# A change to a kernel

A Trainium2 kernel in raw Bass. Each change is traced through the code before it is run; then its result is given, and at the end why.

## The inputs

From the reference program:

~~~python
kernel_name = 'mk_decoder_postln_d1_seqx_r8_9a57c4'
~~~

The reference program's inputs, by name, type and shape:

~~~text
x: float32 [2, 256, 512]
ctx_4096: float32 [2, 512, 512]
L0_attn_ln_w: float32 [512]
L0_attn_ln_b: float32 [512]
L0_attn_Wq: float32 [512, 512]
L0_attn_Wk: float32 [128, 512]
L0_attn_Wv: float32 [128, 512]
L0_attn_Wo: float32 [512, 512]
L0_xattn_x1_scale: float32 [1]
L0_xattn_x1_zp: float32 [1]
L0_xattn_x2_scale: float32 [1]
L0_xattn_x2_zp: float32 [1]
L0_ffn_gate_qweight: int32 [64, 1376]
L0_ffn_gate_scales: float32 [4, 1376]
L0_ffn_gate_qzeros: int32 [4, 172]
L0_ffn_gate_g_idx: int32 [512]
L0_ffn_up_qweight: int32 [64, 1376]
L0_ffn_up_scales: float32 [4, 1376]
L0_ffn_up_qzeros: int32 [4, 172]
L0_ffn_up_g_idx: int32 [512]
L0_ffn_down_qweight: int32 [172, 512]
L0_ffn_down_scales: float32 [10, 512]
L0_ffn_down_qzeros: int32 [10, 64]
L0_ffn_down_g_idx: int32 [1376]
~~~

## The kernel

This version passes the check below. Parts that the changes do not touch are left out, as marked.

~~~python
from contextlib import ExitStack
import concourse.bass as bass
from concourse import mybir
F32, BF16, FP16, I32 = mybir.dt.float32, mybir.dt.bfloat16, mybir.dt.float16, mybir.dt.int32
ALU, ACT, AX = mybir.AluOpType, mybir.ActivationFunctionType, mybir.AxisListType
P = 128
B, S, D = 2, 256, 512
TILES = B * S // P
TPB = S // P
DC = D // P
HEADS, KV, DH = 32, 8, 16
REP = HEADS // KV
QKC = (HEADS + KV) * DH // P
WQ, WK, WV = 0, HEADS * DH, (HEADS + KV) * DH
WALL = (HEADS + 2 * KV) * DH
SET = 8
SETS = HEADS // SET
PAIRS = SET // 2
KROWS = 4 * DH + 2
INTER = 1376
FC = -(-INTER // P)
GU, GD = D // P, INTER // P
MAGIC = 12582912.0
QB = 127.0
LN_EPS = 1e-5
ACT_MIN = 1e-5
PIECES = [(0, 512), (512, 512), (1024, INTER - 1024)]
def fwidth(j):
    return min(P, INTER - j * P)
def down_rows(j):
    if j < 8:
        return j, 8
    if j < 10:
        return 1024 + (j - 8), 2
    return 1280, 1
def gather_units():
    return [("gu", (m, c, p)) for p in range(len(PIECES)) for m in (1, 0) for c in range(DC)] + \
           [("down", j) for j in range(FC)]
def post_steps(b):
    return [(k, b) for k in ("attn_max", "attn_round", "attn_T", "attn_proj", "attn_ln", "ln_T", "ctx_mm", "ctx_ln", "x2_T")]
LEAD = 6
SLOTS = B * SETS * PAIRS
DOWN_EARLY = 5
DOWN_CUTS = [(0, 4), (4, 8), (8, FC)]
def spread(steps, first, last):
    return [(first + n * (last - first) // len(steps), step) for n, step in enumerate(steps)]
def W(n):
    return [("warm", n)] if n else []
def make_plan():
    plan = [("const", 0), ("wsum", 0), ("ln1", 0), ("xqT", 0), ("xqT", 1), ("wscale", 0), ("ln1", 1), ("xqT", 2), ("xqT", 3),
            ("weights", 0), ("rowscale", 0), ("rowscale", 1), ("indices", 0)]
# ... lines 52 to 61 left out
    def max_steps(first, last):
        out = []
        for kind, (s, q, pair) in maxima[first:last]:
            out.append((kind, (s, q, pair)))
            if pair == PAIRS - 1:
                out.append(("max_end", (s, q)))
                if q == TPB - 1:
                    out.append(("maxT", s))
        return out
    extra = {z: [] for z in range(SLOTS + 1)}
    gather = gather_units()
    gu, down = gather[:6 * 4], gather[6 * 4:]
    half = SLOTS // B
    for z, step in spread(gu, 0, half) + spread(post_steps(0), half + 2, half + 9) + spread(down[:DOWN_EARLY], half, SLOTS):
        extra[z].append(step)
    ffn = [("ffn", (0, j)) for j in range(FC)]
    for z, step in spread(ffn[:6], half + 10, SLOTS):
        extra[z].append(step)
    ffn = ffn[6:]
    down = down[DOWN_EARLY:]
    lead = max_steps(0, 2 * LEAD)
    plan += lead[:3] + [("onehots", 0)] + lead[3:6] + [("split_end", 0)] + lead[6:9] + ctx[:1] + lead[9:12] + ctx[1:2] + lead[12:] + ctx[2:3]
    ctx = ctx[3:]
    for z in range(SLOTS):
        ms = max_steps(2 * (z + LEAD), 2 * (z + LEAD) + 2)
        plan += ms[:1] + [("st", (z // 2, z % 2))] + ms[1:]
        e = list(extra[z])
        plan += e[:1]
        if z % 2 == 0 and z >= 2:
            plan += [("pv", z // 2 - 1)]
        if z % PAIRS == 1 and z > PAIRS:
# ... lines 93 to 101 left out
    fill = ffn + down[:2] + [("down_mm", (0, 0, c)) for c in range(2)] + down[2:4] + [("down_mm", (0, 0, 2)), ("down_out", (0, 0))] + \
        [("down_mm", (0, 1, c)) for c in range(3)] + [("down_out", (0, 1))]
    fill = ffn[:] + [down[0], down[1], down[2], down[3], down[4], down[5]]
    for u in range(TPB):
        fill += [("down_mm", (0, u, c)) for c in range(3)] + [("down_out", (0, u))]
    for n, step in enumerate(post):
# ... lines 108 to 110 left out
    for u in range(TPB):
        plan += [("down_mm", (1, u, c)) for c in range(3)]
    plan += [("down_out", (1, u)) for u in range(TPB)]
    return plan
def decoder_layer(nc, x, ctx, wT, woT, ln_w, ln_b, qscal, gidx, sc_all, zq_all, qg, qu, qd, cst, shifts, out):
    plan = make_plan()
    with ExitStack() as stack:
        def sb(name, shape, dt):
            return stack.enter_context(nc.sbuf_tensor(name, shape, dt))
        def sem(name):
            return stack.enter_context(nc.semaphore(name))
        state = sb("state", [P, TILES, D], F32)
        gb = sb("gb", [P, 2, D], F32)
        attn = gb
        tmp = sb("tmp", [P, TPB, 2, D], F32)
# ... lines 126 to 144 left out
        corr = sb("corr", [P, B, D], F32)
# ... lines 146 to 163 left out
        rowT = sb("rowT", [P, DC, B * S], BF16)
# ... lines 165 to 169 left out
        ones16 = sb("ones16", [P, P], BF16)
# ... lines 171 to 173 left out
        shift = sb("shift", [P, 3], I32)
        maxT = sb("maxT", [2 * SET, 2, S], FP16)
        small = sb("small", [P, 64], F32)
        stats = sb("stats", [P, TPB, 8], F32)
        mv = sb("mv", [P, TPB, 4], F32)
        rstd = sb("rstd", [P, TPB], F32)
        amax = sb("amax", [P, TPB, 4], F32)
        row_s = sb("row_s", [P, TILES, 4], F32)
        mrow = sb("mrow", [P, TPB, 2, SET], F32)
        mhalf = sb("mhalf", [P, TPB, 2, SET], FP16)
        recip = sb("recip", [P, 2, 2, PAIRS], F32)
        scal = sb("scal", [P, 4], F32)
        gate_act = trig
        diag = probs_flat[:, 0:TILES * P].rearrange("p (u t) -> p u t", u=TILES)
        w_abs = probs_flat[:, DC * D:2 * DC * D].rearrange("p (c n) -> p c n", c=DC)
        def tmp16(u):
            return tmp[:, u, 0, 0:D // 2].bitcast(BF16)
        magic = small[:, 0:1]
        half_neg = small[:, 1:2]
        top, mid = small[:, 2:3], small[:, 3:4]
        inv_n = small[:, 4:8]
        wsum = small[:, 8:12]
        wmean = small[:, 12:16]
        wscale = small[:, 16:20]
        k_fold = small[:, 20:21]
        inv_s = small[:, 24:26]
        off1, off2, ss = small[:, 26:27], small[:, 27:28], small[:, 28:29]
        ss_off1, ss_off2, ss_off12 = small[:, 29:30], small[:, 30:31], small[:, 31:32]
        r_term = small[:, 32:36]
        st_bank = stack.enter_context(nc.psum_tensor("st_bank", [P, 4, 512], F32))
        dve_bank = [stack.enter_context(nc.psum_tensor(f"dve_bank{i}", [P, 512], F32)) for i in range(2)]
        pv_bank = stack.enter_context(nc.psum_tensor("pv_bank", [P, 512], F32))
        act_bank = stack.enter_context(nc.psum_tensor("act_bank", [P, 512], F32))
        in_x, in_w, in_wo, in_gb, in_cst, in_s = [sem(f"in_x{b}") for b in range(B)], sem("in_w"), sem("in_wo"), sem("in_gb"), sem("in_cst"), sem("in_s")
        in_ctx, in_q, in_sc, in_qd, in_trig = [sem(f"in_ctx{b}") for b in range(B)], sem("in_q"), sem("in_sc"), sem("in_qd"), sem("in_trig")
        dve_step = sem("dve_step")
# ... lines 210 to 212 left out
        bank_full, bank_free = sem("bank_full"), sem("bank_free")
        abank_full, abank_done = sem("abank_full"), sem("abank_done")
# ... lines 215 to 217 left out
        var_ready, rstd_ready = sem("var_ready"), sem("rstd_ready")
        norm_ready, scaled_ready = sem("norm_ready"), sem("scaled_ready")
        diag_ready, vscale_ready = sem("diag_ready"), sem("vscale_ready")
        rowq_ready = sem("rowq_ready")
# ... lines 222 to 228 left out
        attn_ready = sem("attn_ready")
        onehotT_ready, srows_ready = sem("onehotT_ready"), sem("srows_ready")
        wgu_ready, wd_ready = sem("wgu_ready"), sem("wd_ready")
        x2_ready = sem("x2_ready")
        tanh_ready, h_ready = sem("tanh_ready"), sem("h_ready")
        turned_ready, high_ready = sem("turned_ready"), sem("high_ready")
        s_split, s_rest_ready = sem("s_split"), sem("s_rest_ready")
# ... lines 236 to 240 left out
        scratch = nc.dram_tensor("qk_scratch", [B, QKC + 1, P, 2, S], FP16, kind="Internal").ap()
        units = gather_units()
        qk_steps = [i for kind, i in plan if kind == "qk"]
        st_items, n = {}, 0
        for kind, i in plan:
            if kind in ("st", "ffn", "gu", "down"):
                st_items[kind, i] = n
                n += 1
        def wait_taken(eng, item):
            eng.wait_ge(pair_free[item % 2], item // 2 + 1)
        def wait_exp(eng, n, part):
            wait_taken(eng, st_items["st", (n, part)])
        block = stack.enter_context(nc.Block())
        taken = {}
        n = 0
        for kind, i in plan:
# ... lines 257 to 260 left out
        def unit_size(unit):
            kind, i = unit
            return (P, PIECES[i[2]][1]) if kind == "gu" else (fwidth(i), D)
        class Ring:
            def __init__(self, slots):
                self.n, self.slots = 0, slots
            def fill(self, eng, free):
                if self.n >= self.slots:
                    eng.wait_ge(free, self.n - self.slots + 1)
                self.n += 1
                return (self.n - 1) % self.slots
            def take(self, eng, full):
                self.n += 1
                eng.wait_ge(full, self.n)
                return (self.n - 1) % self.slots
        class Pairs:
            def __init__(self):
                self.n = 0
            def fill(self, pe):
                if self.n >= 2:
                    pe.wait_ge(pair_free[self.n % 2], self.n // 2)
                self.n += 1
                return (self.n - 1) % 2
            def take(self, eng=None):
                self.n += 1
                if eng is not None:
                    eng.wait_ge(pair_full, self.n)
                return (self.n - 1) % 2
        @block.sync
        def _(sp):
            xt = x.rearrange("b (u p) d -> p (b u) d", p=P)
            sp.dma_start(state[:, 0:TPB, :], xt[:, 0:TPB, :]).then_inc(in_x[0], 16)
            sp.dma_start(gb[:, 0, :], ln_w.partition_broadcast(P)).then_inc(in_gb, 16)
            sp.dma_start(gb[:, 1, :], ln_b.partition_broadcast(P)).then_inc(in_gb, 16)
            sp.dma_start(ident[:, :], cst[:, 0:P]).then_inc(in_cst, 16)
            sp.dma_start(w_raw, wT).then_inc(in_w, 16)
            sp.dma_start(state[:, TPB:, :], xt[:, TPB:, :]).then_inc(in_x[1], 16)
            sp.dma_start(wo_raw, woT).then_inc(in_wo, 16)
            sp.dma_start(trig[:, :, :], cst[:, P:P + 2 * S]).then_inc(in_trig, 16)
            sp.dma_start(scal[:, :], qscal).then_inc(in_s, 16)
            sp.dma_start(shift[:, :], shifts).then_inc(in_s, 16)
            sp.dma_start(gix[:, :], gidx).then_inc(in_s, 16)
            sp.dma_start(zq[96:P, :], zq_all).then_inc(in_sc, 16)
            sp.dma_start(rowcode[:, :, :], cst[:, P + 2 * S:4 * P + 2 * S]).then_inc(in_s, 16)
            halves = 0
            for kind, i in plan:
                if kind == "qk":
                    b, c = i
                    halves += 1
                    sp.wait_ge(halves_ready, halves)
                    n = 2 if c == QKC - 1 else 1
                    sp.dma_start(scratch[b, c:c + n].rearrange("c p a t -> p c (a t)"),
                                 qk_halves[:, c:c + n, :, :].rearrange("p c a t -> p c (a t)")).then_inc(scratch_ready, 16)
                    if halves % QKC == 0:
                        sp.wait_ge(scratch_ready, 16 * halves)
                        for r, a, kc in ((0, 0, QKC - 1), (1, 0, QKC), (2, 1, QKC), (3, 1, QKC - 1)):
                            dst = qk_stack[DH * r:DH * (r + 1), b, :, :]
                            src = scratch[b, :, :, a, :].rearrange("c (j d) t -> d (c j) t", d=DH)
                            sp.dma_start(dst[:, 0:HEADS, :], src[:, 0:HEADS, :]).then_inc(stack_ready[b], 16)
                            sp.dma_start(dst[:, HEADS:, :], src[:, kc * KV:(kc + 1) * KV, :]).then_inc(stack_ready[b], 16)
                if kind == "weights":
                    for b in range(B):
                        sp.dma_start(ctx_raw[:, b, :, :], ctx[:, b, :, :]).then_inc(in_ctx[b], 16)
                if kind == "rowscale" and i == B - 1:
                    sp.wait_ge(w_ready, 2)
                    sp.dma_start(s_f32[0:96, :], sc_all).then_inc(in_sc, 16)
                    sp.dma_start(packed[0], qg).then_inc(in_q, 16)
                    sp.dma_start(packed[1], qu).then_inc(in_q, 16)
                    sp.dma_start(packed_down[:, :, :], qd).then_inc(in_qd, 16)
                if kind == "maxT":
                    s = i
                    sp.wait_ge(abank_done, taken["maxT", s, s])
                    b, h0 = s // SETS, SET * (s % SETS)
                    for a in range(2):
                        sp.dma_start(qk_stack[4 * DH + a:4 * DH + a + 1, b, h0:h0 + SET, :],
                                     maxT[SET * a:SET * (a + 1), s % 2, :]).then_inc(m_stacked[s % 2], 16)
                if kind == "down_out":
                    b, u = i
                    t = TPB * b + u
                    sp.wait_ge(out_ready, t + 1)
                    sp.dma_start(out.rearrange("b (u p) d -> p (b u) d", p=P)[:, t, :],
                                 state[:, t, :]).then_inc(stored, 16)
            sp.wait_ge(stored, 16 * TILES)
        @block.tensor
        def _(pe):
            ring, aring, pairs = Ring(2), Ring(1), Pairs()
            rows = [0]
            def transpose_rows(k):
                rows[0] += 1
                pe.wait_ge(rowq_ready, rows[0])
                aring.fill(pe, abank_done)
                dst = act_bank[:, 0:D // 2].bitcast(BF16)
                src = tmp16(k)
                for c in range(DC):
                    last = pe.transpose(dst[:, c * P:(c + 1) * P], src[:, c * P:(c + 1) * P], ident16[:, :])
                last.then_inc(abank_full, 1)
            for kind, i in plan:
                if kind == "warm":
                    pe.wait_ge(abank_done, aring.n)
                    for _ in range(i):
                        pe.matmul(act_bank[:, 0:P], ones16[:, :], ones16[:, :], start=True, stop=True)
                if kind == "wscale":
                    pe.wait_ge(wsum_ready, 4)
                    k = ring.fill(pe, bank_free)
                    pe.matmul(dve_bank[k][:, 0:4], ones[:, :], wsum, start=True, stop=True).then_inc(bank_full, 1)
                if kind == "xqT":
                    if i == 0:
# ... lines 368 to 408 left out
                if kind == "max":
# ... lines 410 to 414 left out
                    for e in range(2):
                        h = h0 + 2 * pair + e
                        last = pe.matmul(dve_bank[k][:, e * S:(e + 1) * S], qk_stack[0:4 * DH, b, h, q * P:(q + 1) * P],
                                         qk_stack[0:4 * DH, b, HEADS + h // REP, :], start=True, stop=True)
                    last.then_inc(bank_full, 1)
                if kind == "maxT":
                    pe.wait_ge(m_ready, TPB * (i + 1))
# ... lines 422 to 424 left out
                        last = pe.transpose(dst[0:2 * SET, q * P:(q + 1) * P],
                                            mhalf[:, q, :, :].rearrange("p a h -> p (a h)"), identh[:, :])
                    last.then_inc(abank_full, 1)
                if kind in ("gu", "down"):
                    if kind == "gu":
                        m, c, piece = i
                        n0, nn = PIECES[piece]
                        col, kk = DC * m + c, P
                        if i == (1, 0, 0):
                            pe.wait_ge(abank_done, taken["onehots", 0, 2])
                            pe.wait_ge(srows_ready, 1)
                            pe.wait_ge(z_ready, 1)
# ... lines 437 to 439 left out
                    if kind == "down":
                        zeros, scales = (s_rows[rows_, 0:8 * P].rearrange("p (v i) -> p v i", i=P)[:, :, 0:D // 8]
                                         for rows_ in (slice(96, P), slice(0, 96)))
                    n = units.index((kind, i))
                    a = pairs.fill(pe)
                    pe.matmul(st_bank[0:kk, 2 * a, 0:nn], onehot[96:P, col, 0:kk], zeros,
                              start=True, stop=False, tile_position=(96, 0))
                    pe.matmul(st_bank[0:kk, 2 * a + 1, 0:nn], onehot[0:96, col, 0:kk], scales, start=True, stop=True)
                    pe.wait_ge(nib_ready, n + 1)
                    pe.matmul(st_bank[0:kk, 2 * a, 0:nn], ident16[0:kk, 0:kk], nib16[0:kk, n % 2, 0:nn],
                              start=False, stop=True).then_inc(pair_full, 1)
                if kind == "st":
                    n, part = i
# ... lines 453 to 490 left out
                if kind == "attn_proj":
                    for u in range(TPB):
                        t = TPB * i + u
                        pe.wait_ge(w_ready, 2)
                        pe.wait_ge(abank_done, taken["attn_T", i, u])
                        k = ring.fill(pe, bank_free)
                        for kc in range(DC):
                            last = pe.matmul(dve_bank[k][:, :], rowT[:, kc, t * P:(t + 1) * P], wo_q[:, kc, :],
                                             start=(kc == 0), stop=(kc == DC - 1))
                        last.then_inc(bank_full, 1)
                if kind == "ln_T":
                    for u in range(TPB):
                        transpose_rows(u)
                if kind == "ctx_mm":
                    for u in range(TPB):
                        t = TPB * i + u
                        pe.wait_ge(abank_done, taken["ln_T", i, u])
                        k = ring.fill(pe, bank_free)
                        for kc in range(DC):
                            last = pe.matmul(dve_bank[k][:, 0:1], rowT[:, kc, t * P:(t + 1) * P], ones16[:, 0:1],
                                             start=(kc == 0), stop=(kc == DC - 1))
                        last.then_inc(bank_full, 1)
                        k = ring.fill(pe, bank_free)
                        for kc in range(DC):
                            last = pe.matmul(dve_bank[k][:, :], rowT[:, kc, t * P:(t + 1) * P], ctx_q[:, i, kc, :],
                                             start=(kc == 0), stop=(kc == DC - 1))
                        last.then_inc(bank_full, 1)
                if kind == "x2_T":
                    for u in range(TPB):
# ... lines 520 to 560 left out
        def _(act):
            aring, pairs = Ring(1), Pairs()
            counts = {"norm": 0}
            def scale_rows(src):
                for u in range(TPB):
                    counts["norm"] += 1
                    act.wait_ge(norm_ready, counts["norm"])
                    act.activation(tmp[:, u, 1, :], src(u), ACT.Copy, scale=amax[:, u, 2:3]).then_inc(scaled_ready, 1)
            def evacuate_rows(t):
                aring.take(act, abank_full)
                act.activation(rowT[:, :, t * P:(t + 1) * P],
                               act_bank[:, 0:D // 2].bitcast(BF16).rearrange("p (c t) -> p c t", c=DC),
                               ACT.Copy).then_inc(abank_done, 1)
            def cast(n):
                kk, nn = unit_size(units[n])
                act.wait_ge(unpacked, n + 1)
                if n >= 2:
                    wait_taken(act, st_items[units[n - 2]])
                act.activation(nib16[0:kk, n % 2, 0:nn], nibbles[0:kk, n % 2, 0:nn], ACT.Copy).then_inc(nib_ready, 1)
            for kind, i in plan:
# ... lines 581 to 629 left out
                if kind == "onehots":
                    for n0 in range(0, 19, 8):
                        aring.take(act, abank_full)
                        n1 = min(19, n0 + 8)
                        act.activation(onehot[:, n0:n1, :],
                                       act_bank[:, :].bitcast(BF16).rearrange("p (k r) -> p k r", r=P)[:, 0:n1 - n0, :],
                                       ACT.Copy).then_inc(abank_done, 1)
                if kind == "split":
                    act.wait_ge(in_sc, 32)
# ... lines 639 to 642 left out
                    act.activation(s_rows[32:64, :], s_rest[32:64, :], ACT.Copy).then_inc(s_split, 1)
                    act.activation(s_part[64:96, :], s_rest[64:96, :], ACT.Copy).then_inc(s_split, 1)
                    cast(0)
                if kind in ("gu", "down"):
                    n = units.index((kind, i))
                    kk, nn = unit_size(units[n])
                    a = pairs.take(act)
                    act.activation(nib16[0:kk, n % 2, 0:nn], st_bank[0:kk, 2 * a, 0:nn], ACT.Copy).then_inc(centred_ready, 1)
                    if n + 1 < len(units):
                        cast(n + 1)
                if kind == "maxT":
                    s = i
                    aring.take(act, abank_full)
                    if s >= 2:
                        act.wait_ge(m_stacked[s % 2], 32 * (s // 2))
                    act.activation(maxT[:, s % 2, :], act_bank[0:2 * SET, 0:S // 2].bitcast(FP16), ACT.Copy).then_inc(abank_done, 1)
                if kind == "st":
                    n, part = i
# ... lines 661 to 671 left out
                    act.activation(oT[:, s % 2, :], pv_bank[:, :], ACT.Copy).then_inc(oT_ready, 1)
                if kind == "attn_max":
                    scale_rows(lambda u: attn[:, u, :])
                if kind in ("attn_T", "ln_T"):
                    for u in range(TPB):
                        evacuate_rows(TPB * i + u)
                if kind == "x2_T":
                    for u in range(TPB):
                        t = TPB * i + u
                        aring.take(act, abank_full)
                        act.activation(x2T[:, :, t * P:(t + 1) * P],
                                       act_bank[:, :].rearrange("p (c t) -> p c t", c=DC), ACT.Copy).then_inc(abank_done, 1)
                if kind == "ffn":
                    b, j = i
# ... lines 686 to 693 left out
        def _(pool):
            n = 0
            steps = [0]
            def done(ins):
                steps[0] += 1
                ins.then_inc(pool_step, 1)
                pool.wait_ge(pool_step, steps[0])
            done(pool.memset(v_rows[:, :, :, :], 0.0))
            done(pool.memset(qk_stack[4 * DH:KROWS, :, HEADS:, :], -1.0))
            pool.memset(v_rows[:, :, :, DH:DH + 1], 1.0).then_inc(v_cleared, 1)
            pool.wait_ge(v_cleared, 1)
            pool.wait_ge(const_ready, 1)
            for kind, i in plan:
                if kind in ("ln1", "attn_proj", "ctx_mm") or (kind == "down_out"):
                    for u in range(1 if kind == "down_out" else TPB):
                        u = i[1] if kind == "down_out" else u
                        n += 1
                        pool.wait_ge(var_ready, n)
                        pool.tensor_tensor(rstd[:, u:u + 1], mv[:, u, 2:3], half_neg, ALU.pow).then_inc(rstd_ready, 1)
                        pool.wait_ge(rstd_ready, n)
                if kind == "indices":
                    pool.wait_ge(in_s, 64)
                    f = gixf
                    done(pool.tensor_copy(f[:, 0, :], gix[:, :]))
                    gu_cols, d_cols = slice(0, 2 * DC), slice(2 * DC, 19)
                    for cols, g in ((gu_cols, GU), (d_cols, GD)):
                        done(pool.tensor_scalar(f[:, 1, cols], f[:, 0, cols], 0.0, float(g), ALU.is_lt, ALU.mult))
                    done(pool.tensor_tensor(f[:, 2, :], f[:, 0, :], f[:, 1, :], ALU.add))
                    for cols, g in ((gu_cols, GU), (d_cols, GD)):
                        done(pool.tensor_scalar(f[:, 0, cols], f[:, 2, cols], 0.0, float(g - 1), ALU.max, ALU.min))
                    for k in range(19):
                        done(pool.tensor_scalar(onehotT[:, k, :], rowcode[:, 0 if k < DC else 1 if k < 2 * DC else 2, :],
                                                f[:, 0, k:k + 1], None, ALU.is_equal))
                    pool.sem_inc(onehotT_ready, 1)
                if kind == "split":
                    pool.wait_ge(s_split, 2)
                    pool.tensor_tensor(s_rest[0:96, :], s_f32[0:96, :], s_part[0:96, :], ALU.subtract).then_inc(s_rest_ready, 1)
                    pool.wait_ge(s_rest_ready, 1)
                if kind == "ints":
                    pool.wait_ge(z_ints_ready, 1)
                    z = z_int[96:P, :, :]
                    for dst, src in ((s_rows[96:P, 0:1024].rearrange("p (v i) -> p v i", v=8), z[:, :, 0:128]),
                                     (s_rows[96:P, 1024:1280].rearrange("p (c i r) -> p r c i", c=2, r=4),
                                      z[:, :, 128:160].rearrange("p (r c) i -> p r c i", c=2)),
                                     (s_rows[96:P, 1280:INTER].rearrange("p (i v) -> p v i", v=8), z[:, :, 160:172])):
                        done(pool.tensor_scalar(dst, src, -1.0, -1.0, ALU.mult, ALU.add))
                    pool.sem_inc(z_ready, 1)
                if kind == "split_end":
                    pool.wait_ge(s_split, 4)
                    pool.tensor_tensor(s_rows[64:96, :], s_rest[64:96, :], s_part[64:96, :], ALU.subtract).then_inc(srows_ready, 1)
                    pool.wait_ge(srows_ready, 1)
        @block.vector
        def _(dve):
            ring = Ring(2)
            steps, lns, scaled = [0], [0], [0]
            def link(*instructions):
                for ins in instructions:
                    steps[0] += 1
                    ins.then_inc(dve_step, 1)
                dve.wait_ge(dve_step, steps[0])
            def statistics(tiles):
                link(*[dve.bn_stats(stats[:, t % TPB, 0:6], state[:, t, :]) for t in tiles])
                link(*[dve.bn_aggr(mv[:, t % TPB, 0:2], stats[:, t % TPB, 0:6]) for t in tiles])
                for t in tiles:
                    dve.tensor_scalar(mv[:, t % TPB, 2:3], mv[:, t % TPB, 1:2], LN_EPS, None, ALU.add).then_inc(var_ready, 1)
                lns[0] += len(tiles)
            def normalise(tiles):
                dve.wait_ge(rstd_ready, lns[0])
                link(*[dve.tensor_scalar(state[:, t, :], state[:, t, :], mv[:, t % TPB, 0:1], rstd[:, t % TPB:t % TPB + 1],
                                         ALU.subtract, ALU.mult) for t in tiles])
            def unpack(n):
                kind, i = units[n]
                kk, nn = unit_size(units[n])
                if kind == "gu":
                    m, c, piece = i
                    n0 = PIECES[piece][0]
                    src, amount = packed[m][:, n0:n0 + nn], 4 * c
                else:
                    part = 0 if i < 8 else 1 if i < 10 else 2
                    src, amount = packed_down[0:kk, part, :], 4 * (i - (0, 8, 10)[part])
                dve.tensor_scalar(nibbles[0:kk, n % 2, 0:nn], src, amount, 15, ALU.logical_shift_right,
                                  ALU.bitwise_and).then_inc(unpacked, 1)
            def quantise_rows(tiles, src):
                link(*[dve.tensor_reduce(amax[:, u, 0:1], src(u), AX.X, ALU.max, apply_absolute_value=True) for u in range(TPB)])
                link(*[dve.tensor_scalar(row_s[:, t, 0:1], amax[:, u, 0:1], ACT_MIN, 1.0 / QB, ALU.max, ALU.mult)
                       for u, t in enumerate(tiles)])
            for kind, i in plan:
                if kind == "const":
                    link(dve.memset(magic, MAGIC), dve.memset(half_neg, -0.5), dve.memset(top, MAGIC + 255.0), dve.memset(mid, 127.0),
                         dve.memset(ones[:, :], 1.0), dve.memset(ones16[:, :], 1.0),
                         dve.memset(inv_n[:, 0:1], 1.0 / (HEADS * DH * D)), dve.memset(inv_n[:, 1:3], 1.0 / (KV * DH * D)),
                         dve.memset(inv_n[:, 3:4], 1.0 / (D * D)))
# ... lines 786 to 788 left out
                if kind == "wscale":
                    k = ring.take(dve, bank_full)
                    link(dve.tensor_tensor(wmean, dve_bank[k][:, 0:4], inv_n, ALU.mult))
                    dve.tensor_scalar(wmean, wmean, 1e-5, None, ALU.max).then_inc(bank_free, 1)
                    dve.wait_ge(bank_free, 1)
                    dve.reciprocal(wscale, wmean).then_inc(wscale_ready, 1)
                    link(dve.tensor_scalar(k_fold, wmean[:, 1:2], float(DH) ** -0.5, None, ALU.mult))
# ... lines 796 to 803 left out
                if kind == "weights":
# ... lines 805 to 816 left out
                    link(dve.tensor_scalar(wo_q[:, :, :], wo_raw, MAGIC, MAGIC, ALU.add, ALU.subtract))
                    dve.tensor_scalar(wo_q[:, :, :], wo_q[:, :, :], 1.0, -1.0, ALU.min, ALU.max).then_inc(w_ready, 1)
                if kind == "ln1":
                    b = i
# ... lines 821 to 823 left out
                    dve.wait_ge(in_gb, 32)
                    if b >= 1:
                        dve.wait_ge(abank_done, taken["xqT", TPB * b - 1, TPB * b - 1])
                    link(*[dve.scalar_tensor_tensor(out=tmp[:, u, 1, :], in0=state[:, t, :], scalar=mv[:, u, 0:1],
                                                    in1=gb[:, 0, :], op0=ALU.subtract, op1=ALU.mult)
                           for u, t in enumerate(tiles)])
                    dve.wait_ge(rstd_ready, lns[0])
                    link(*[dve.scalar_tensor_tensor(out=tmp[:, u, 0, :], in0=tmp[:, u, 1, :], scalar=rstd[:, u:u + 1],
                                                    in1=gb[:, 1, :], op0=ALU.mult, op1=ALU.add) for u in range(TPB)])
                    quantise_rows(tiles, lambda u: tmp[:, u, 0, :])
                    for u, t in enumerate(tiles):
                        dve.reciprocal(amax[:, u, 2:3], row_s[:, t, 0:1]).then_inc(norm_ready, 1)
# ... lines 836 to 840 left out
                    for u in range(TPB):
                        dve.tensor_scalar(tmp16(u), tmp[:, u, 1, :], MAGIC, MAGIC, ALU.add, ALU.subtract).then_inc(rowq_ready, 1)
                if kind == "rowscale":
                    b = i
# ... lines 845 to 927 left out
                    dve.sem_inc(wgu_ready if kind == "gu" else wd_ready, 1)
# ... lines 929 to 951 left out
                if kind == "attn_round":
                    scaled[0] += TPB
                    dve.wait_ge(scaled_ready, scaled[0])
                    for u in range(TPB):
                        dve.tensor_scalar(tmp16(u), tmp[:, u, 1, :], MAGIC, MAGIC, ALU.add, ALU.subtract).then_inc(rowq_ready, 1)
                if kind == "attn_proj":
                    tiles = range(TPB * b, TPB * b + TPB)
                    for t in tiles:
                        k = ring.take(dve, bank_full)
                        dve.scalar_tensor_tensor(out=state[:, t, :], in0=dve_bank[k][:, :], scalar=row_s[:, t, 2:3],
                                                 in1=state[:, t, :], op0=ALU.mult, op1=ALU.add).then_inc(bank_free, 1)
                    dve.wait_ge(bank_free, ring.n)
                    statistics(tiles)
                if kind == "attn_ln":
                    tiles = range(TPB * b, TPB * b + TPB)
                    normalise(tiles)
                    link(*[dve.tensor_scalar(tmp[:, u, 1, :], state[:, t, :], inv_s[:, 0:1], scal[:, 1:2], ALU.mult, ALU.add)
                           for u, t in enumerate(tiles)])
                    link(*[dve.tensor_scalar(tmp[:, u, 1, :], tmp[:, u, 1, :], 0.0, 255.0, ALU.max, ALU.min) for u in range(TPB)])
                    for u in range(TPB):
                        link(dve.tensor_scalar(tmp[:, u, 1, :], tmp[:, u, 1, :], MAGIC, MAGIC, ALU.add, ALU.subtract))
                    for u in range(TPB):
                        dve.tensor_scalar(tmp16(u), tmp[:, u, 1, :], 128.0, None, ALU.subtract).then_inc(rowq_ready, 1)
                if kind == "ctx_mm":
                    tiles = range(TPB * b, TPB * b + TPB)
                    for t in tiles:
                        k = ring.take(dve, bank_full)
                        dve.tensor_scalar(r_term[:, t:t + 1], dve_bank[k][:, 0:1], ss_off2, None, ALU.mult).then_inc(bank_free, 1)
                        dve.wait_ge(bank_free, ring.n)
                        link(dve.scalar_tensor_tensor(out=state[:, t, :], in0=state[:, t, :], scalar=r_term[:, t:t + 1],
                                                      in1=corr[:, b, :], op0=ALU.add, op1=ALU.add))
                        k = ring.take(dve, bank_full)
                        dve.scalar_tensor_tensor(out=state[:, t, :], in0=dve_bank[k][:, :], scalar=ss, in1=state[:, t, :],
                                                 op0=ALU.mult, op1=ALU.add).then_inc(bank_free, 1)
                    dve.wait_ge(bank_free, ring.n)
                    statistics(tiles)
                if kind == "ctx_ln":
# ... lines 989 to 1017 left out
def kernel(**inputs):
# ... lines 1019 to 1022 left out
    def pack(m):
        return np.ascontiguousarray(m.reshape(-1, P, m.shape[1]).transpose(1, 0, 2))
# ... lines 1025 to 1077 left out
    args = [nc.dram_tensor(n, v.shape, mybir.dt.from_np(v.dtype), kind="ExternalInput").ap() for n, v in arrays.items()]
    out = nc.dram_tensor("out", (B, S, D), F32, kind="ExternalOutput").ap()
# ... lines 1080 to 1083 left out
~~~

## The check

Each version is built for the chip and then run in the instruction-level simulator with its race detector on. The run must end, and the outputs must be finite and agree with the reference within bounds. A version can fail by a data race, a semaphore race, a deadlock, NaN or inf, wrong values, a read of memory that it has not written, or a refusal by the build. The simulator fills memory that was never written with NaN and refuses most reads of bytes that still belong to an earlier tile.

## Change 1, to the kernel above

~~~diff
--- before.py
+++ after.py
@@ -37,15 +37,13 @@
     return [("gu", (m, c, p)) for p in range(len(PIECES)) for m in (1, 0) for c in range(DC)] + \
            [("down", j) for j in range(FC)]
 def post_steps(b):
-    return [(k, b) for k in ("attn_max", "attn_round", "attn_T", "attn_proj", "attn_ln", "ln_T", "ctx_mm", "ctx_ln", "x2_T")]
+    return [(k, b) for k in ("attn_max", "attn_round", "attn_T", "attn_proj", "attn_ln", "ln_round", "ln_T", "ctx_mm", "ctx_ln", "x2_T")]
 LEAD = 6
 SLOTS = B * SETS * PAIRS
 DOWN_EARLY = 5
 DOWN_CUTS = [(0, 4), (4, 8), (8, FC)]
 def spread(steps, first, last):
     return [(first + n * (last - first) // len(steps), step) for n, step in enumerate(steps)]
-def W(n):
-    return [("warm", n)] if n else []
 def make_plan():
     plan = [("const", 0), ("wsum", 0), ("ln1", 0), ("xqT", 0), ("xqT", 1), ("wscale", 0), ("ln1", 1), ("xqT", 2), ("xqT", 3),
             ("weights", 0), ("rowscale", 0), ("rowscale", 1), ("indices", 0)]
@@ -84,9 +82,9 @@
     ctx = ctx[3:]
     for z in range(SLOTS):
         ms = max_steps(2 * (z + LEAD), 2 * (z + LEAD) + 2)
-        plan += ms[:1] + [("st", (z // 2, z % 2))] + ms[1:]
+        plan += ms[:1] + [("st", (z // 2, z % 2))]
         e = list(extra[z])
-        plan += e[:1]
+        plan += e[:1] + ms[1:]
         if z % 2 == 0 and z >= 2:
             plan += [("pv", z // 2 - 1)]
         if z % PAIRS == 1 and z > PAIRS:
@@ -111,7 +109,22 @@
     for u in range(TPB):
         plan += [("down_mm", (1, u, c)) for c in range(3)]
     plan += [("down_out", (1, u)) for u in range(TPB)]
-    return plan
+    return split_units(plan)
+def split_units(plan):
+    out, late = [], []
+    for step in plan:
+        if step[0] in ("gu", "down"):
+            out += late + [("pre", step)]
+            late = [step]
+        elif step[0] in ("max", "norm", "attn_max", "attn_proj", "ctx_mm"):
+            out += [step] + late
+            late = []
+        elif step[0] in ("st", "ffn", "down_mm"):
+            out += late + [step]
+            late = []
+        else:
+            out += [step]
+    return out
 def decoder_layer(nc, x, ctx, wT, woT, ln_w, ln_b, qscal, gidx, sc_all, zq_all, qg, qu, qd, cst, shifts, out):
     plan = make_plan()
     with ExitStack() as stack:
@@ -174,9 +187,9 @@
         shift = sb("shift", [P, 3], I32)
         maxT = sb("maxT", [2 * SET, 2, S], FP16)
         small = sb("small", [P, 64], F32)
-        stats = sb("stats", [P, TPB, 8], F32)
-        mv = sb("mv", [P, TPB, 4], F32)
-        rstd = sb("rstd", [P, TPB], F32)
+        stats = sb("stats", [P, TILES, 8], F32)
+        mv = sb("mv", [P, TILES, 4], F32)
+        rstd = sb("rstd", [P, TILES], F32)
         amax = sb("amax", [P, TPB, 4], F32)
         row_s = sb("row_s", [P, TILES, 4], F32)
         mrow = sb("mrow", [P, TPB, 2, SET], F32)
@@ -190,7 +203,8 @@
             return tmp[:, u, 0, 0:D // 2].bitcast(BF16)
         magic = small[:, 0:1]
         half_neg = small[:, 1:2]
-        top, mid = small[:, 2:3], small[:, 3:4]
+        top, mid, unmagic = small[:, 2:3], small[:, 3:4], small[:, 36:37]
+        row_sum = small[:, 37:41]
         inv_n = small[:, 4:8]
         wsum = small[:, 8:12]
         wmean = small[:, 12:16]
@@ -229,6 +243,7 @@
         attn_ready = sem("attn_ready")
         onehotT_ready, srows_ready = sem("onehotT_ready"), sem("srows_ready")
         wgu_ready, wd_ready = sem("wgu_ready"), sem("wd_ready")
+        x1_ready, x1_scaled, x1_rounded, x1_cast = sem("x1_ready"), sem("x1_scaled"), sem("x1_rounded"), sem("x1_cast")
         x2_ready = sem("x2_ready")
         tanh_ready, h_ready = sem("tanh_ready"), sem("h_ready")
         turned_ready, high_ready = sem("turned_ready"), sem("high_ready")
@@ -243,8 +258,8 @@
         qk_steps = [i for kind, i in plan if kind == "qk"]
         st_items, n = {}, 0
         for kind, i in plan:
-            if kind in ("st", "ffn", "gu", "down"):
-                st_items[kind, i] = n
+            if kind in ("st", "ffn", "pre"):
+                st_items[i if kind == "pre" else (kind, i)] = n
                 n += 1
         def wait_taken(eng, item):
             eng.wait_ge(pair_free[item % 2], item // 2 + 1)
@@ -345,9 +360,12 @@
         def _(pe):
             ring, aring, pairs = Ring(2), Ring(1), Pairs()
             rows = [0]
-            def transpose_rows(k):
-                rows[0] += 1
-                pe.wait_ge(rowq_ready, rows[0])
+            def transpose_rows(k, t=None):
+                if t is None:
+                    rows[0] += 1
+                    pe.wait_ge(rowq_ready, rows[0])
+                else:
+                    pe.wait_ge(x1_cast, t + 1)
                 aring.fill(pe, abank_done)
                 dst = act_bank[:, 0:D // 2].bitcast(BF16)
                 src = tmp16(k)
@@ -355,10 +373,6 @@
                     last = pe.transpose(dst[:, c * P:(c + 1) * P], src[:, c * P:(c + 1) * P], ident16[:, :])
                 last.then_inc(abank_full, 1)
             for kind, i in plan:
-                if kind == "warm":
-                    pe.wait_ge(abank_done, aring.n)
-                    for _ in range(i):
-                        pe.matmul(act_bank[:, 0:P], ones16[:, :], ones16[:, :], start=True, stop=True)
                 if kind == "wscale":
                     pe.wait_ge(wsum_ready, 4)
                     k = ring.fill(pe, bank_free)
@@ -425,12 +439,14 @@
                         last = pe.transpose(dst[0:2 * SET, q * P:(q + 1) * P],
                                             mhalf[:, q, :, :].rearrange("p a h -> p (a h)"), identh[:, :])
                     last.then_inc(abank_full, 1)
-                if kind in ("gu", "down"):
+                if kind == "pre":
+                    n = units.index(i)
+                    kind, i = i
                     if kind == "gu":
                         m, c, piece = i
                         n0, nn = PIECES[piece]
                         col, kk = DC * m + c, P
-                        if i == (1, 0, 0):
+                        if n == 0:
                             pe.wait_ge(abank_done, taken["onehots", 0, 2])
                             pe.wait_ge(srows_ready, 1)
                             pe.wait_ge(z_ready, 1)
@@ -440,7 +456,6 @@
                     if kind == "down":
                         zeros, scales = (s_rows[rows_, 0:8 * P].rearrange("p (v i) -> p v i", i=P)[:, :, 0:D // 8]
                                          for rows_ in (slice(96, P), slice(0, 96)))
-                    n = units.index((kind, i))
                     a = pairs.fill(pe)
                     pe.matmul(st_bank[0:kk, 2 * a, 0:nn], onehot[96:P, col, 0:kk], zeros,
                               start=True, stop=False, tile_position=(96, 0))
@@ -500,16 +515,11 @@
                         last.then_inc(bank_full, 1)
                 if kind == "ln_T":
                     for u in range(TPB):
-                        transpose_rows(u)
+                        transpose_rows(u, TPB * i + u)
                 if kind == "ctx_mm":
                     for u in range(TPB):
                         t = TPB * i + u
                         pe.wait_ge(abank_done, taken["ln_T", i, u])
-                        k = ring.fill(pe, bank_free)
-                        for kc in range(DC):
-                            last = pe.matmul(dve_bank[k][:, 0:1], rowT[:, kc, t * P:(t + 1) * P], ones16[:, 0:1],
-                                             start=(kc == 0), stop=(kc == DC - 1))
-                        last.then_inc(bank_full, 1)
                         k = ring.fill(pe, bank_free)
                         for kc in range(DC):
                             last = pe.matmul(dve_bank[k][:, :], rowT[:, kc, t * P:(t + 1) * P], ctx_q[:, i, kc, :],
@@ -643,10 +653,12 @@
                     act.activation(s_rows[32:64, :], s_rest[32:64, :], ACT.Copy).then_inc(s_split, 1)
                     act.activation(s_part[64:96, :], s_rest[64:96, :], ACT.Copy).then_inc(s_split, 1)
                     cast(0)
-                if kind in ("gu", "down"):
-                    n = units.index((kind, i))
-                    kk, nn = unit_size(units[n])
+                if kind == "pre":
+                    n = units.index(i)
+                    kk, nn = unit_size(i)
                     a = pairs.take(act)
+                    if n >= 2:
+                        wait_taken(act, st_items[units[n - 2]])
                     act.activation(nib16[0:kk, n % 2, 0:nn], st_bank[0:kk, 2 * a, 0:nn], ACT.Copy).then_inc(centred_ready, 1)
                     if n + 1 < len(units):
                         cast(n + 1)
@@ -672,6 +684,18 @@
                     act.activation(oT[:, s % 2, :], pv_bank[:, :], ACT.Copy).then_inc(oT_ready, 1)
                 if kind == "attn_max":
                     scale_rows(lambda u: attn[:, u, :])
+                if kind == "attn_ln":
+                    for u in range(TPB):
+                        t = TPB * i + u
+                        act.wait_ge(x1_ready, t + 1)
+                        act.activation(tmp[:, u, 1, :], state[:, t, :], ACT.Relu, scale=inv_s[:, 0:1],
+                                       bias=scal[:, 1:2]).then_inc(x1_scaled, 1)
+                if kind == "ln_round":
+                    for u in range(TPB):
+                        t = TPB * i + u
+                        act.wait_ge(x1_rounded, t + 1)
+                        act.activation(tmp16(u), tmp[:, u, 1, :], ACT.Identity, bias=unmagic,
+                                       accum_out=row_sum[:, t:t + 1]).then_inc(x1_cast, 1)
                 if kind in ("attn_T", "ln_T"):
                     for u in range(TPB):
                         evacuate_rows(TPB * i + u)
@@ -704,12 +728,11 @@
             pool.wait_ge(v_cleared, 1)
             pool.wait_ge(const_ready, 1)
             for kind, i in plan:
-                if kind in ("ln1", "attn_proj", "ctx_mm") or (kind == "down_out"):
-                    for u in range(1 if kind == "down_out" else TPB):
-                        u = i[1] if kind == "down_out" else u
+                if kind in ("ln1", "attn_proj", "ctx_mm", "down_out"):
+                    for t in [TPB * i[0] + i[1]] if kind == "down_out" else range(TPB * i, TPB * i + TPB):
                         n += 1
                         pool.wait_ge(var_ready, n)
-                        pool.tensor_tensor(rstd[:, u:u + 1], mv[:, u, 2:3], half_neg, ALU.pow).then_inc(rstd_ready, 1)
+                        pool.tensor_tensor(rstd[:, t:t + 1], mv[:, t, 2:3], half_neg, ALU.pow).then_inc(rstd_ready, 1)
                         pool.wait_ge(rstd_ready, n)
                 if kind == "indices":
                     pool.wait_ge(in_s, 64)
@@ -752,14 +775,14 @@
                     ins.then_inc(dve_step, 1)
                 dve.wait_ge(dve_step, steps[0])
             def statistics(tiles):
-                link(*[dve.bn_stats(stats[:, t % TPB, 0:6], state[:, t, :]) for t in tiles])
-                link(*[dve.bn_aggr(mv[:, t % TPB, 0:2], stats[:, t % TPB, 0:6]) for t in tiles])
+                link(*[dve.bn_stats(stats[:, t, 0:6], state[:, t, :]) for t in tiles])
+                link(*[dve.bn_aggr(mv[:, t, 0:2], stats[:, t, 0:6]) for t in tiles])
                 for t in tiles:
-                    dve.tensor_scalar(mv[:, t % TPB, 2:3], mv[:, t % TPB, 1:2], LN_EPS, None, ALU.add).then_inc(var_ready, 1)
+                    dve.tensor_scalar(mv[:, t, 2:3], mv[:, t, 1:2], LN_EPS, None, ALU.add).then_inc(var_ready, 1)
                 lns[0] += len(tiles)
             def normalise(tiles):
                 dve.wait_ge(rstd_ready, lns[0])
-                link(*[dve.tensor_scalar(state[:, t, :], state[:, t, :], mv[:, t % TPB, 0:1], rstd[:, t % TPB:t % TPB + 1],
+                link(*[dve.tensor_scalar(state[:, t, :], state[:, t, :], mv[:, t, 0:1], rstd[:, t:t + 1],
                                          ALU.subtract, ALU.mult) for t in tiles])
             def unpack(n):
                 kind, i = units[n]
@@ -779,7 +802,7 @@
                        for u, t in enumerate(tiles)])
             for kind, i in plan:
                 if kind == "const":
-                    link(dve.memset(magic, MAGIC), dve.memset(half_neg, -0.5), dve.memset(top, MAGIC + 255.0), dve.memset(mid, 127.0),
+                    link(dve.memset(magic, MAGIC), dve.memset(half_neg, -0.5), dve.memset(top, MAGIC + 255.0), dve.memset(unmagic, -(MAGIC + 128.0)), dve.memset(mid, 127.0),
                          dve.memset(ones[:, :], 1.0), dve.memset(ones16[:, :], 1.0),
                          dve.memset(inv_n[:, 0:1], 1.0 / (HEADS * DH * D)), dve.memset(inv_n[:, 1:3], 1.0 / (KV * DH * D)),
                          dve.memset(inv_n[:, 3:4], 1.0 / (D * D)))
@@ -824,12 +847,12 @@
                     dve.wait_ge(in_gb, 32)
                     if b >= 1:
                         dve.wait_ge(abank_done, taken["xqT", TPB * b - 1, TPB * b - 1])
-                    link(*[dve.scalar_tensor_tensor(out=tmp[:, u, 1, :], in0=state[:, t, :], scalar=mv[:, u, 0:1],
+                    link(*[dve.scalar_tensor_tensor(out=tmp[:, u, 1, :], in0=state[:, t, :], scalar=mv[:, t, 0:1],
                                                     in1=gb[:, 0, :], op0=ALU.subtract, op1=ALU.mult)
                            for u, t in enumerate(tiles)])
                     dve.wait_ge(rstd_ready, lns[0])
-                    link(*[dve.scalar_tensor_tensor(out=tmp[:, u, 0, :], in0=tmp[:, u, 1, :], scalar=rstd[:, u:u + 1],
-                                                    in1=gb[:, 1, :], op0=ALU.mult, op1=ALU.add) for u in range(TPB)])
+                    link(*[dve.scalar_tensor_tensor(out=tmp[:, u, 0, :], in0=tmp[:, u, 1, :], scalar=rstd[:, t:t + 1],
+                                                    in1=gb[:, 1, :], op0=ALU.mult, op1=ALU.add) for u, t in enumerate(tiles)])
                     quantise_rows(tiles, lambda u: tmp[:, u, 0, :])
                     for u, t in enumerate(tiles):
                         dve.reciprocal(amax[:, u, 2:3], row_s[:, t, 0:1]).then_inc(norm_ready, 1)
@@ -965,21 +988,19 @@
                 if kind == "attn_ln":
                     tiles = range(TPB * b, TPB * b + TPB)
                     normalise(tiles)
-                    link(*[dve.tensor_scalar(tmp[:, u, 1, :], state[:, t, :], inv_s[:, 0:1], scal[:, 1:2], ALU.mult, ALU.add)
-                           for u, t in enumerate(tiles)])
-                    link(*[dve.tensor_scalar(tmp[:, u, 1, :], tmp[:, u, 1, :], 0.0, 255.0, ALU.max, ALU.min) for u in range(TPB)])
-                    for u in range(TPB):
-                        link(dve.tensor_scalar(tmp[:, u, 1, :], tmp[:, u, 1, :], MAGIC, MAGIC, ALU.add, ALU.subtract))
-                    for u in range(TPB):
-                        dve.tensor_scalar(tmp16(u), tmp[:, u, 1, :], 128.0, None, ALU.subtract).then_inc(rowq_ready, 1)
+                    for t in tiles:
+                        dve.sem_inc(x1_ready, 1)
+                if kind == "ln_round":
+                    for u in range(TPB):
+                        dve.wait_ge(x1_scaled, TPB * b + u + 1)
+                        dve.tensor_scalar(tmp[:, u, 1, :], tmp[:, u, 1, :], 255.0, MAGIC, ALU.min, ALU.add).then_inc(x1_rounded, 1)
                 if kind == "ctx_mm":
                     tiles = range(TPB * b, TPB * b + TPB)
+                    dve.wait_ge(x1_cast, TPB * (b + 1))
+                    link(*[dve.tensor_scalar(r_term[:, t:t + 1], row_sum[:, t:t + 1], ss_off2, None, ALU.mult) for t in tiles])
+                    link(*[dve.scalar_tensor_tensor(out=state[:, t, :], in0=state[:, t, :], scalar=r_term[:, t:t + 1],
+                                                    in1=corr[:, b, :], op0=ALU.add, op1=ALU.add) for t in tiles])
                     for t in tiles:
-                        k = ring.take(dve, bank_full)
-                        dve.tensor_scalar(r_term[:, t:t + 1], dve_bank[k][:, 0:1], ss_off2, None, ALU.mult).then_inc(bank_free, 1)
-                        dve.wait_ge(bank_free, ring.n)
-                        link(dve.scalar_tensor_tensor(out=state[:, t, :], in0=state[:, t, :], scalar=r_term[:, t:t + 1],
-                                                      in1=corr[:, b, :], op0=ALU.add, op1=ALU.add))
                         k = ring.take(dve, bank_full)
                         dve.scalar_tensor_tensor(out=state[:, t, :], in0=dve_bank[k][:, :], scalar=ss, in1=state[:, t, :],
                                                  op0=ALU.mult, op1=ALU.add).then_inc(bank_free, 1)
~~~

### Trace

1. The hunks, in order.
 - `post_steps` gains `ln_round`; `W` goes.
 - `ms[1:]` moves behind `e[:1]`.
 - `split_units` puts a `pre` before each `gu`/`down` and delays the original step.
 - `stats`, `mv`, `rstd` go from TPB to TILES columns.
 - `unmagic` is `small` 36 and `row_sum` is 37:41. Four `x1_*` semaphores are new.
 - `st_items` is keyed through `pre`.
 - PE: `transpose_rows` may wait on `x1_cast`; warm matmuls go; the gather matmuls move to `pre`; the `ones16` row-sum matmul goes.
 - ACT: the gather half moves to `pre`; new `attn_ln` and `ln_round` bodies.
 - Pool indexes by t.
 - DVE: t indices, `unmagic` memset, new `attn_ln`, `ln_round` and `ctx_mm`.

2. Columns. `r_term` is 32:36, `unmagic` 36, `row_sum` 37:41, inside 64; the printed names end at 36, so nothing overlaps. SBUF growth is 64+32+8 = 104 bytes per partition; the total cannot be formed.

3. Statistics. For ln1, attn_proj and ctx_mm, Pool walks t = 0,1 for i=0 and 2,3 for i=1; for `down_out` (1,0) it takes t=2. DVE writes `mv[:, t, 2:3]` with `var_ready`, Pool waits n, writes `rstd[:, t:t+1]`, and `normalise` waits `rstd_ready` at `lns[0]`. Both engines keep plan order among these steps. The printed ln1 readers use t as well. Calls in lines 989 to 1017 are left out.

4. Does `split_units` let ACT and DVE block each other? ACT at `pre` n copies the centred values, then `cast(n+1)` waits `unpacked` for n+2 and `wait_taken` for unit n-1. Unit n-1's DVE step is emitted by `out += late + [("pre", step)]`, before `pre` n. The lines that place `unpack(n+1)` on DVE are left out, so take the hard case: it sits in DVE's step n. Then between `pre` n and step n, DVE must not need an ACT action that follows `pre` n.

5. Run batch 0. half=16. The ten post steps fall at 18+7n//10: attn_max 18, attn_round 18, attn_T 19, attn_proj 20, attn_ln 20, ln_round 21, ln_T 22, ctx_mm 22, ctx_ln 23, x2_T 24. Early downs are at 16, 19, 22, 25, 28. At z=16, `pre` is followed by `ms[1:]`; its max releases the step. At z=19, down comes after attn_T in `extra`, and z=20 opens with a max that releases it before attn_proj. At z=22, down follows ctx_mm and z=23's first max releases it. At z=25, the second max does. At z=28, no maxima remain, and the ffn appended there releases it (`late + [step]`). The gather steps at z=0..15 meet maxima each slot. Thus no held step spans attn_ln to ln_round or ln_round to ctx_mm here. Lines 93 to 101 are left out, so the exact place of the remaining `e` is unseen.

6. Batch 1. `fill` has 5 ffn, 6 downs and 8 final steps, 19 in all, interleaved with ten post steps; the interleaving lines are left out. In the hard case, one trap would be a `pre` before attn_T or ln_round with no later fill step before the DVE wait in attn_proj or ctx_mm. With near two fill steps per post step, the next `pre` or `down_mm` releases the held one. A `pre` between attn_ln and ln_round is harmless: ACT ran attn_ln before it. All six downs precede the first `down_mm`, so no step is lost.

7. Can pair order break? PE's `Pairs.fill` counts pre, st and ffn in plan order, the same order as `st_items`. A held step is emitted before any following st, ffn or pre, so at most one item is outstanding behind it. Before unit n's matmul, `nib_ready` n+1 comes from `cast(n)` in ACT's `pre` n-1. ACT's overwrite of `nib16[n % 2]` follows `pair_full`, after the matmul read it, and DVE's read of n-2 is covered by the new `wait_taken`.

8. New LN path for batch 0. `normalise` ends in `link`, so state is written before `x1_ready` reaches 1 and 2. ACT waits t+1 and writes `tmp[:, u, 1, :]`, with `x1_scaled`. DVE waits u+1, rounds in place, `x1_rounded`; ACT waits t+1, writes `tmp16(u)`, `x1_cast`; PE waits t+1. Batch 1 uses 3 and 4 on each. Every semaphore has one incrementing engine, and the values do not mix with `rowq_ready`, whose PE count no longer includes ln_T.

9. Does an old reader remain? PE's attn_T read of `tmp16(u)` ended before ACT took `abank_full` in attn_T, earlier on ACT. attn_round's read of `tmp[:, u, 1, :]` preceded `rowq_ready`, which PE waited on for that transpose. PE's attn_proj reads of `rowT` precede `bank_full`, DVE's statistics, and hence `x1_ready`, ahead of ACT's ln_T evacuation. DVE's ctx_mm writes to `state` follow `x1_cast`, hence ACT's read of it. All are chained.

10. Who writes the ACT operands? `unmagic` is set in const under `link`; `inv_s` and `scal` were already used by DVE at this step, and `x1_ready` carries that order. The Trainium skill's ScalarE page allows scale and bias as per-partition pointers, computes one fused scale-and-bias, and gives an accumulator output of fp32 results summed along the free dim. It does not say whether the destination must be cleared; a plain output of the sum is what `row_sum` needs.

11. Arithmetic. Relu gives the lower clamp, min 255 then +MAGIC rounds to integer. MAGIC+128 = 12583040 is below 2^24, so `unmagic` is exact and Identity returns q-128 in -128..127, exact in BF16. `row_sum` then equals the dropped matmul's sum (at most 65536 in size, exact). The fused affine may flip a rare tie, a small effect.

12. Ring counts in ctx_mm: PE fills once per t and DVE takes once per t, so both dropped the same two per batch. `r_term` and the corr add are each linked before the bank result is added to `state`.

13. One unseen name: DVE's ln_round uses `b`, set for post steps in left-out lines, as are any uses of `W`. Printed code shows no fault there.

14. Weighing: no race, unmatched count or wrong value follows from the printed lines. The riskiest new access is ACT's `tmp16(u)` write with `row_sum`, closed by `act.wait_ge(x1_rounded, t + 1)` and the readers' `x1_cast` waits. The residual risk is a deadlock in the unseen interleaving or a stale `b`. The forecast is a pass.

Verdict before the run: it passes the check (chance of passing: 83 in 100).

### Result

The version passed the check.

## Why change 1 passed

A near version failed with a data race:

~~~text
RaceCondition: Single-core race (core 0)
WRITE(mv) without proper synchronization with prior op READ(mv) which is Pool instruction #49, but this WRITE is only synchronized with Pool instructions through #48.
Prior Instruction I-2057 :  PL TensorTensor wait:S[var_ready]>=11 out=[dt.float32@rstd_set:[[2, 128], [1, 1]]] in=[dt.float32@mv_set+2:[[8, 128], [1, 1]], dt.float32@small_set+1:[[64, 128], [1, 1]]] op=AluOpType.pow  update:S[rstd_ready]++1
[cut]
~~~

From that version to this one (the hunks that bear on the fault; one other is left out):

~~~diff
--- before.py
+++ after.py
@@ -188,7 +188,7 @@
         maxT = sb("maxT", [2 * SET, 2, S], FP16)
         small = sb("small", [P, 64], F32)
-        stats = sb("stats", [P, TPB, 8], F32)
-        mv = sb("mv", [P, TPB, 4], F32)
-        rstd = sb("rstd", [P, TPB], F32)
+        stats = sb("stats", [P, TILES, 8], F32)
+        mv = sb("mv", [P, TILES, 4], F32)
+        rstd = sb("rstd", [P, TILES], F32)
         amax = sb("amax", [P, TPB, 4], F32)
         row_s = sb("row_s", [P, TILES, 4], F32)
@@ -729,10 +729,9 @@
             pool.wait_ge(const_ready, 1)
             for kind, i in plan:
-                if kind in ("ln1", "attn_proj", "ctx_mm") or (kind == "down_out"):
-                    for u in range(1 if kind == "down_out" else TPB):
-                        u = i[1] if kind == "down_out" else u
+                if kind in ("ln1", "attn_proj", "ctx_mm", "down_out"):
+                    for t in [TPB * i[0] + i[1]] if kind == "down_out" else range(TPB * i, TPB * i + TPB):
                         n += 1
                         pool.wait_ge(var_ready, n)
-                        pool.tensor_tensor(rstd[:, u:u + 1], mv[:, u, 2:3], half_neg, ALU.pow).then_inc(rstd_ready, 1)
+                        pool.tensor_tensor(rstd[:, t:t + 1], mv[:, t, 2:3], half_neg, ALU.pow).then_inc(rstd_ready, 1)
                         pool.wait_ge(rstd_ready, n)
                 if kind == "indices":
@@ -777,12 +776,12 @@
                 dve.wait_ge(dve_step, steps[0])
             def statistics(tiles):
-                link(*[dve.bn_stats(stats[:, t % TPB, 0:6], state[:, t, :]) for t in tiles])
-                link(*[dve.bn_aggr(mv[:, t % TPB, 0:2], stats[:, t % TPB, 0:6]) for t in tiles])
+                link(*[dve.bn_stats(stats[:, t, 0:6], state[:, t, :]) for t in tiles])
+                link(*[dve.bn_aggr(mv[:, t, 0:2], stats[:, t, 0:6]) for t in tiles])
                 for t in tiles:
-                    dve.tensor_scalar(mv[:, t % TPB, 2:3], mv[:, t % TPB, 1:2], LN_EPS, None, ALU.add).then_inc(var_ready, 1)
+                    dve.tensor_scalar(mv[:, t, 2:3], mv[:, t, 1:2], LN_EPS, None, ALU.add).then_inc(var_ready, 1)
                 lns[0] += len(tiles)
             def normalise(tiles):
                 dve.wait_ge(rstd_ready, lns[0])
-                link(*[dve.tensor_scalar(state[:, t, :], state[:, t, :], mv[:, t % TPB, 0:1], rstd[:, t % TPB:t % TPB + 1],
+                link(*[dve.tensor_scalar(state[:, t, :], state[:, t, :], mv[:, t, 0:1], rstd[:, t:t + 1],
                                          ALU.subtract, ALU.mult) for t in tiles])
             def unpack(n):
~~~

The change's riskiest spot is the LayerNorm scratch, because the plan, as before the change, mixes work of two batches: `fill` holds `("down_out", (0, u))`, interleaved with the post steps of batch 1. DVE's `statistics` writes `mv` and waits for no Pool read. Only a later `dve.wait_ge(rstd_ready, lns[0])` shows that Pool has finished. A second `statistics` placed between one call and that wait is therefore safe only if it writes other columns. `mv = sb("mv", [P, TILES, 4], F32)` with index `t` gives each tile its own columns, so batch 0 uses 0 and 1 and batch 1 uses 2 and 3.

The near version kept `[P, TPB, 4]` and `t % TPB`. Its message shows the Pool `pow` at `S[var_ready]>=11` reading `mv_set+2`, tile slot 0, and a later write of `mv` synchronized only through Pool instruction #48, not #49. The writer is not printed. Likely value 11 is `ctx_mm` of batch 1, slot 0, and the writer is the statistics of `("down_out", (0, 0))`, placed before `ctx_ln` waits.

The passing kernel before the change had the same shared columns; likely its nine post steps put an `rstd_ready` wait between, but the interleaving lines are left out. The deciding rule, that an overwrite must be ordered after the prior read, comes from the message.

On a chip. No chip run of this version is shown, and a pass in the simulator leaves that open.

The trace in hindsight. The forecast was right. Step 3 came nearest: it matched Pool's `t` with the DVE readers and named the `rstd_ready` wait at `lns[0]`, but never asked whether two batches share columns while a Pool read is pending, the risk that the near run shows. Step 14 ranked the `tmp16(u)` write with `row_sum` as riskiest instead. Steps 4, 5, 6 and 13 rested partly on left-out lines, and step 6 on a guess of about two fill steps per post step. The pass settles, for the simulator, the doubts over a deadlock in that interleaving and a stale `b`.

To carry over. When a plan change interleaves steps of two batches that share small per-tile scratch, check for each overwrite that a wait on the other engine's last read lies between, or that the batches index different columns.
